# A change to a kernel

A Trainium2 kernel in raw Bass. Each change is traced through the code before it is run; then its result is given, and at the end why.

## The inputs

From the reference program:

~~~python
kernel_name = 'mk_gps_d1_gnn_r16_01db31'
~~~

The reference program's inputs, by name, type and shape:

~~~text
x: float32 [3125, 256]
src: int32 [53125]
dst: int32 [53125]
edge_weight: float32 [53125]
L0_gnn_W: float32 [256, 256]
L0_gnn_b: float32 [256]
L0_mix_Wq: float32 [256, 256]
L0_mix_Wk: float32 [256, 256]
L0_mix_Wv: float32 [256, 256]
L0_mix_Wm: float32 [256, 256]
L0_mix_W1: float32 [512, 512]
L0_mix_W2: float32 [512, 256]
L0_mix_g1: float32 [256]
L0_mix_b1: float32 [256]
L0_mix_g2: float32 [256]
L0_mix_b2: float32 [256]
L0_ffn_gate_w: float32 [256, 16]
L0_ffn_gate_b: float32 [16]
L0_ffn_w1: float32 [16, 256, 512]
L0_ffn_w2: float32 [16, 256, 512]
L0_ffn_w3: float32 [16, 512, 256]
~~~

## The kernel

This version passes the check below. Parts that the changes do not touch are left out, as marked.

~~~python
from contextlib import ExitStack
import concourse.bass as bass
from concourse import mybir
ALU = mybir.AluOpType
ACT = mybir.ActivationFunctionType
F32 = mybir.dt.float32
BF16 = mybir.dt.bfloat16
I32 = mybir.dt.int32
AX = mybir.AxisListType.X
DVE = (mybir.EngineType.DVE,)
PE = (mybir.EngineType.PE,)
SP = (mybir.EngineType.SP,)
P = 128
# ... lines 14 to 17 left out
def gps_layer(nc, x, src, dst, edge_weight, gnn_W, gnn_b, Wq, Wk, Wv, Wm, W1, W2, g1, b1, g2, b2,
# ... lines 19 to 25 left out
    NG = 13
    COLS = -(-E // P)
    GE = COLS // NG
    GT = GE
    LAST_ROW = E - (P - 1) * COLS
    BINS = NT
    CROSS = BINS - 1
    STEPS = GT + CROSS
    FIELDS = 3
    CH = 8
    CHUNKS = GE // CH
# ... lines 37 to 43 stand in the diff
    UNITS = GT // 2 + PAIRS
    HID = W1.shape[1]
    HC = HID // P
    NE = gate_w.shape[1]
    EH = ew1.shape[2]
    EHC = EH // P
    ETILES = (2 * N + NE * (P - 1)) // P
    HD = C // HEADS
# ... lines 52 to 58 stand in the diff
    with ExitStack() as ctx:
        def sb(name, shape, dt=F32):
            return ctx.enter_context(nc.sbuf_tensor(name, shape, dt))
        def sem(name):
            return ctx.enter_context(nc.semaphore(name))
        xnT = sb("xnT", [P, KC, NT * P])
# ... lines 65 to 68 left out
        ident = sb("ident", [P, P])
        iota = sb("iota", [P, P])
        iota_all = sb("iota_all", [P, NT * P])
        before = sb("before", [P, P])
        after = sb("after", [P, P])
        ones = sb("ones", [P, P])
# ... lines 75 to 92 left out
        slots = sb("slots", [P, 2, NT], I32)
        slot_parts = sb("slot_parts", [P, 2, 2, NT], I32)
        token = sb("token", [P, NT, 3])
        token_tile = sb("token_tile", [P, ETILES])
        token_of = sb("token_of", [P, ETILES], I32)
        gates = sb("gates", [P, 2, NT])
        owner = sb("owner", [1, ETILES], I32)
# ... lines 100 to 104 left out
        edge_i = sb("edge_i", [P, 2, COLS], I32)
        edge = sb("edge", [P, FIELDS, COLS])
        bin_f = edge_i[:, 1, :].bitcast(F32)
        in_bin = sb("in_bin", [P, BINS, GE])
        count = sb("count", [P, 1 + BINS * GE])
        in_tile = sb("in_tile", [P, CH, GT])
        record = [sb(f"record{k}", [P, CH, FIELDS, GT]) for k in range(2)]
        in_slot = [sb(f"in_slot{k}", [P, CH, P]) for k in range(2)]
        place_i = sb("place_i", [P, 3, GE], I32)
        place_f = sb("place_f", [P, GE])
# ... lines 115 to 127 stand in the diff
        def ring(width, slots_=U, start=None):
            if start is not None:
                at[0] = start
            a = arena[:, at[0]:at[0] + slots_ * width].rearrange("p (s c) -> p s c", c=width)
            at[0] += slots_ * width
            return a
# ... lines 134 to 136 left out
        assert at[0] <= 2 * GT * C
# ... lines 138 to 143 left out
        assert at[0] <= 2 * GT * C
# ... lines 145 to 155 left out
        assert e_end + NT * P <= 2 * GT * C
# ... lines 157 to 159 left out
        back_at = sb("back_at", [P, ETILES], I32)
# ... lines 161 to 169 left out
                n *= s
            a = arena[:, r_at[0]:r_at[0] + n]
            r_at[0] += n
            if len(shape) == 2:
                a = a.rearrange("p (a b) -> p a b", b=shape[1])
            return a if dt == F32 else a.bitcast(dt)
# ... lines 176 to 183 stand in the diff
        gnn_turned, gnnT_ready = sem("gnn_turned"), sem("gnnT_ready")
        xn_turned, xnT_kept, ky_made, y_kept, k_exp, k_ready = sem("xn_turned"), sem("xnT_kept"), sem("ky_made"), sem("y_kept"), sem("k_exp"), sem("k_ready")
        xk_added, xk_ready, kv_made, kvd_ready = sem("xk_added"), sem("xk_ready"), sem("kv_made"), sem("kvd_ready")
# ... lines 187 to 192 stand in the diff
        ring_att, ring_msg, ring_msgT, ring_msgT_sb = sem("ring_att"), sem("ring_msg"), sem("ring_msgT"), sem("ring_msgT_sb")
        ring_mm, ring_n1, ring_n1T, ring_n1T_sb = sem("ring_mm"), sem("ring_n1"), sem("ring_n1T"), sem("ring_n1T_sb")
        ring_h, ring_h_sb, ring_h2, ring_h2_read = sem("ring_h"), sem("ring_h_sb"), sem("ring_h2"), sem("ring_h2_read")
        ring_x1 = sem("ring_x1")
        ring_n3, n3_stored, ring_n3T, ring_n3T_sb, ring_gate, logits_made = sem("ring_n3"), sem("n3_stored"), sem("ring_n3T"), sem("ring_n3T_sb"), sem("ring_gate"), sem("logits_made")
        ring_var = [sem(f"ring_var{n}") for n in range(3)]
        ring_std = [sem(f"ring_std{n}") for n in range(3)]
        logits_neg, exp_ready, choice_counts, choice_prefix, slots_ready = sem("logits_neg"), sem("exp_ready"), sem("choice_counts"), sem("choice_prefix"), sem("slots_ready")
        etiles_made, row_numbers, tile_numbers = sem("etiles_made"), sem("row_numbers"), sem("tile_numbers")
        places_made, tokens_summed, tokens_ready = sem("places_made"), sem("tokens_summed"), sem("tokens_ready")
        e_weights = [sem(f"e_weights{s}") for s in range(WS)]
        e_rows = [sem(f"e_rows{s}") for s in range(WS)]
        e_turned, e_feat, e_h1, e_h2, e_silu, e_hidden, e_out, e_out_sb = (
            sem("e_turned"), sem("e_feat"), sem("e_h1"), sem("e_h2"), sem("e_silu"), sem("e_hidden"), sem("e_out"), sem("e_out_sb"))
        e_saved = [sem(f"e_saved{s}") for s in range(WS)]
        chosen_back, out_ready, out_written = [sem(f"chosen_back{i}") for i in range(TURNS)], sem("out_ready"), sem("out_written")
# ... lines 209 to 212 left out
        def tile_of(a, i, j):
            return a[:].rearrange("p (a b) c -> p a b c", b=U)[:, bass.ds(i, 1), j, :].rearrange("p a c -> p (a c)")
        def xnT_of(k, i, j):
            return xnT[:, k, :].rearrange("p (a b c) -> p a b c", b=U, c=P)[:, bass.ds(i, 1), j, :].rearrange("p a c -> p (a c)")
        def edges_of(a, g, k=None):
            first = g * GE + (0 if k is None else k * CH)
            return a[:, first:first + (GE if k is None else CH)]
        count_begin = count[:, 0:BINS * GE].rearrange("p (b c) -> p b c", c=GE)[:, :, 0]
        count_end = count[:, 1:1 + BINS * GE].rearrange("p (b c) -> p b c", c=GE)[:, :, GE - 1]
# ... lines 222 to 230 left out
        def _(sp):
            sp.sem_inc(n3_stored, 16)
# ... lines 233 to 241 left out
            for a, b in ((edge_i[:, 0, :], src), (edge_i[:, 1, :], dst), (edge[:, 2, :], edge_weight)):
# ... lines 243 to 281 left out
            def e_owner(q, s):
                return nc.values_load(owner[0:1, :].rearrange("p (a b) -> p a b", b=WS)[:, bass.ds(q, 1), s], engines=SP,
                                   min_val=0, max_val=NE - 1,
                                   skip_runtime_bounds_check_because="it is a minimum with NE - 1 of a count")
            def e_load_weights(e, s, kinds):
                for w, b, k in kinds:
                    sp.dma_start(w[s].rearrange("p (k n) -> p k n", k=k),
                                 b.rearrange("e (k p) n -> e p k n", p=P)[bass.ds(e, 1), :, :, :].rearrange("e p k n -> (e p) k n"))\
# ... lines 290 to 309 left out
            for i in range(TURNS):
                whole = U if i < TURNS - 1 else U - 1
                for c, to in ((0, back0[i]), (1, back1[i])):
                    first = (c * NT + i * U) * P
                    sp.dma_start(to[:, 0:whole, :], chosen_rows[first:first + whole * P, :].rearrange("(t p) c -> p t c", p=P)).then_inc(chosen_back[i], 16)
                    if whole < U:
                        first += whole * P
                        sp.dma_start(to[0:LAST, whole, :], chosen_rows[first:first + LAST, :]).then_inc(chosen_back[i], 16)
# ... lines 318 to 327 left out
        def _(act):
            for s in (ring_qexp, ring_msgT_sb, ring_n1T_sb, ring_h_sb, ring_n3T_sb, *ring_std):
                act.sem_inc(s, U)
            act.sem_inc(e_silu, 2)
            act.wait_ge(consts_ready, 1)
            def x_roots(i):
                own = slice(i * U, (i + 1) * U)
                act.wait_ge(var_ready, i + 1)
                act.activation(x_root[:, 0, own], x_stat[:, own, 7], ACT.Sqrt, bias=epsc[:, 0:1]).then_inc(std_ready, 1)
            def slot_hot(g, k):
                act.wait_ge(places_ready, g + 1)
                if g * CHUNKS + k >= 2:
                    act.wait_ge(reordered, g * CHUNKS + k - 1)
                for c in range(CH):
# ... lines 342 to 347 stand in the diff
                    act.wait_ge(xn_turned, t + 1)
                    act.activation(xnT[:, :, t * P:(t + 1) * P], bank[j][:, 0:C].rearrange("p (k c) -> p k c", k=KC), ACT.Copy)\
                        .then_inc(xnT_kept, 1)
            x_roots(0)
            x_roots(1)
            act.wait_ge(gnn_turned, 1)
            act.activation(wky[:, :, C:2 * C], bank[6][:, :].rearrange("p (k n) -> p k n", k=KC), ACT.Copy).then_inc(gnnT_ready, 1)
            keep_turned(0)
            x_roots(2)
            slot_hot(0, 0)
            slot_hot(0, 1)
            x_roots(3)
            slot_hot(0, 2)
            x_roots(4)
            slot_hot(0, 3)
            for i in range(TURNS):
                for j in range(U):
                    t = i * U + j
                    act.wait_ge(ky_made, t + 1)
                    if i >= 1:
                        act.wait_ge(k_ready, t - U + 1)
                    act.activation(k_neg[:, j, :], bank[j][:, 0:C], ACT.Relu, scale=-1.0)
                    if i >= 2 and j == 0:
                        act.wait_ge(y_stored[i % 2], 16 * (i // 2))
# ... lines 372 to 386 stand in the diff
                act.wait_ge(ring_qneg, ready(i * U + j))
                act.nop(nofuse=True)
                act.activation(neg[:, j, :], neg[:, j, :], ACT.Exp).then_inc(ring_qexp, 1)
            def copy_out(i, j, produced, b, to, done):
                act.wait_ge(produced, ready(i * U + j))
                act.nop(nofuse=True)
                act.activation(to, bank[b][:, 0:C], ACT.Copy).then_inc(done, 1)
# ... lines 394 to 410 left out
            def dense(i, past):
# ... lines 412 to 421 left out
                for j in range(U):
# ... lines 423 to 425 left out
                    if past is not None:
# ... lines 427 to 442 left out
            for c in range(2):
                act.wait_ge(etiles_made, c + 1)
                act.activation(numbered[:, c, :, 0, :], in_etile[:, c, :, :], ACT.Copy, scale=token[:, 0, 0:1]).then_inc(row_numbers, 1)
# ... lines 446 to 454 left out
        def _(pool):
            pool.memset(edge_i[96:P, :, LAST_ROW:COLS], 0)
            pool.memset(edge[96:P, 2, LAST_ROW:COLS], 0.0)
# ... lines 458 to 460 left out
            pool.memset(epsc[:, :], LN_EPS)
            pool.memset(ones[:, :], 1.0)
            pool.memset(ident[:, :], 0.0)
            pool.memset(before[:, :], 1.0)
            pool.memset(after[:, :], 1.0)
# ... lines 466 to 474 stand in the diff
            pool.affine_select(out=before[:, :], in_=before[:, :], compare_op=ALU.is_gt, fill=0.0, base=0,
                               pattern=[[1, P]], channel_multiplier=-1)
            pool.affine_select(out=after[:, :], in_=after[:, :], compare_op=ALU.is_gt, fill=0.0, base=0,
                               pattern=[[-1, P]], channel_multiplier=1)
# ... lines 479 to 484 stand in the diff
            pool.iota(token[:, :, 0], [[0, NT]], base=0, channel_multiplier=1, allow_small_or_imprecise_dtypes=True)
            for c in range(2):
                pool.iota(token[:, :, 1 + c], [[1, NT]], base=1 + c * NT, channel_multiplier=0, allow_small_or_imprecise_dtypes=True)
            pool.iota(spare_row[:, :], [[P, ETILES]], base=(2 * NT + 1) * P, channel_multiplier=1, allow_small_or_imprecise_dtypes=True)
            pool.wait_ge(biases_loaded, 32)
            pool.tensor_tensor(bias_row[:, 0, :], bias_row[:, 0, :], bias_row[:, 1, :], ALU.add)
            for i in range(TURNS):
                own = slice(i * U, (i + 1) * U)
                pool.wait_ge(xn_ready, i + 1)
                pool.tensor_tensor(agg[:, own, :], agg[:, own, :], xn[:, own, :], ALU.add)
                pool.drain()
                pool.tensor_tensor(agg[:, own, :], agg[:, own, :], bias_row[:, 0, :].unsqueeze(1).to_broadcast([P, U, C]), ALU.add)
            pool.drain().then_inc(base_ready, 1)
            def gather(g):
                h = g % 2
                pool.wait_ge(list_ready, g + 1)
                if g >= 2:
                    pool.wait_ge(met, (g - 1) * STEPS)
                for t in range(GT):
                    pool.indirect_dma_start(rows[h][:, t, :], None, y_rows,
                                            bass.IndirectOffsetOnAxis(ap=gather_i[h][:, t:t + 1], axis=0)).then_inc(gathered[h][t // GC], 16)
# ... lines 506 to 508 left out
            for g in range(NG):
                gather(g)
            for c in range(2):
                pool.wait_ge(etiles_made, c + 1)
                pool.tensor_tensor(numbered[:, c, :, 1, :], in_etile[:, c, :, :],
                                   token[:, :, 1 + c].unsqueeze(2).to_broadcast([P, NT, ETILES]), ALU.mult).then_inc(tile_numbers, 1)
            def e_gather(n):
                pool.indirect_dma_start(e_x[:, n % WS, :], None, n3_rows, bass.IndirectOffsetOnAxis(ap=token_of[:, n:n + 1], axis=0))\
                    .then_inc(e_rows[n % WS], 16)
            def e_save(n):
                pool.wait_ge(e_out_sb, n + WS + 1)
                pool.indirect_dma_start(chosen_rows, bass.IndirectOffsetOnAxis(ap=back_at[:, n:n + 1], axis=0), e_y[:, n % WS, :], None)\
# ... lines 521 to 531 left out
        def _(pe):
            for s in (ring_q, ring_att, ring_msgT, ring_mm, ring_n1T, ring_h, ring_h2, ring_n3T):
                pe.sem_inc(s, U)
            for s in (e_turned, e_h1, e_h2, e_out):
                pe.sem_inc(s, 2)
            def turn(j, a, b=None):
                for k in range(KC):
                    last = pe.transpose(bank[j if b is None else b][:, k * P:(k + 1) * P], a[:, j, k * P:(k + 1) * P], ident[:, :])
                return last
            def project(j, w, n):
                for k in range(KC):
                    last = pe.matmul(bank[j][:, 0:n], feat[:, j, k * P:(k + 1) * P], w[:, k, 0:n],
                                     start=(k == 0), stop=(k == KC - 1))
                return last
            pe.wait_ge(consts_ready, 1)
# ... lines 547 to 556 stand in the diff
                pe.wait_ge(slot_hot_ready, g * CHUNKS + k + 1)
                if k == 0:
                    pe.matmul(bins_of_tiles, ones[0:BINS, :], meets[:, :], start=True, stop=True)
                for c in range(CH):
# ... lines 561 to 566 stand in the diff
                    t = i * U + j
                    if i >= 1:
                        pe.wait_ge(k_ready, t - U + 1)
                        pe.wait_ge(y_kept, t - U + 1)
                    for k in range(KC):
                        last = pe.transpose(bank[j][:, k * P:(k + 1) * P], xn[:, t, k * P:(k + 1) * P], ident[:, :])
# ... lines 573 to 580 left out
            def sum_xk(i):
                for j in range(U):
# ... lines 583 to 588 left out
                    for m in range(KC):
                        last = pe.matmul(bank[6][:, m:m + 1], keys_of[0:tokens, j, m * P:(m + 1) * P], ones[0:tokens, 0:1],
# ... lines 591 to 594 left out
            for m in range(KC):
                for k in range(KC):
                    last = pe.transpose(bank[6][:, k * C + m * P:k * C + (m + 1) * P], gnn_raw[:, m, k * P:(k + 1) * P], ident[:, :])
            last.then_inc(gnn_turned, 1)
            turn_xn(0)
            pe.wait_ge(gnnT_ready, 1)
            for i in range(TURNS):
                project_ky(i)
                if i == 0:
# ... lines 604 to 609 stand in the diff
                sum_xk(i)
                if i >= 1:
                    reorder(1, i - 1)
            pe.wait_ge(xk_ready, 1)
            for m in range(KC):
                for k in range(KC):
                    last = pe.matmul(bank[6][:, (m + 1) * P:(m + 2) * P], XK[:, k, m * P:(m + 1) * P], wv[:, k, m * P:(m + 1) * P],
                                     start=(k == 0), stop=(k == KC - 1))
            last.then_inc(kv_made, 1)
# ... lines 619 to 624 stand in the diff
                        pe.wait_ge(gathered[h][t // GC], 16 * GC * (g // 2 + 1))
                    pe.wait_ge(hot_ready, n + 1)
                    if t % 2 == 0 and g * UNITS + t // 2 >= RING:
# ... lines 628 to 640 stand in the diff
                    pe.wait_ge(hot_ready, n + 1)
                    if b % 2 == 0:
                        pe.wait_ge(evicted, evictions_before(g, unit))
                    pe.matmul(bank_of(g, unit)[:, (b % 2) * C:(b % 2 + 1) * C], hot[:, n % HOTS, :],
                              rows[h][:, bass.ds(row_of[b], 1), :].rearrange("p t c -> p (t c)"),
                              start=True, stop=True).then_inc(met, 1)
                    if g + 2 < NG and b in (2, 10, 18):
                        reorder(g + 2, (b + 6) // 8)
            for g in range(NG):
                add_up(g)
            pe.wait_ge(weights_loaded, 16 * 11)
            pe.wait_ge(evicted, NG * EVICTS)
# ... lines 653 to 708 left out
            def dense(i, past):
                for j in range(U):
                    query(i, j)
                if past is not None:
# ... lines 713 to 721 left out
                for j in range(U):
# ... lines 723 to 725 left out
                    if past is not None:
# ... lines 727 to 739 left out
            pe.matmul(bank[7][:, 32:32 + NE], ones[:, :], tiny[:, 0, 0:NE], start=True, stop=True).then_inc(choice_prefix, 1)
# ... lines 741 to 749 left out
            def e_turn(n, q, s):
# ... lines 751 to 754 left out
                for k in range(KC):
                    last = pe.transpose(bank[4 + h][:, k * P:(k + 1) * P], e_x[:, s, k * P:(k + 1) * P], ident[:, :])
# ... lines 757 to 794 left out
        def _(dve):
            for s in (ring_qneg, ring_qelu, ring_msg, ring_n1, ring_h2_read, ring_x1, ring_n3, *ring_var):
                dve.sem_inc(s, U)
            dve.sem_inc(logits_made, 1)
            for s in (e_feat, e_hidden):
                dve.sem_inc(s, 2)
            dve.sem_inc(e_out_sb, WS)
# ... lines 802 to 809 left out
            def x_norm(i):
                dve.wait_ge(std_ready, i + 1)
                own = slice(i * U, (i + 1) * U)
                dve.reciprocal(x_root[:, 1, own], x_root[:, 0, own])
                dve.drain()
                for t in range(i * U, (i + 1) * U):
                    last = dve.tensor_scalar(xn[:, t, :], agg[:, t, :], x_stat[:, t, 6:7], x_root[:, 1, t:t + 1],
                                             ALU.subtract, ALU.mult)
                last.then_inc(xn_ready, 1)
            def count_bins(g):
                dve.tensor_tensor(in_bin[:, :, :], edges_of(bin_f, g).unsqueeze(1).to_broadcast([P, BINS, GE]),
                                  iota[:, 0:BINS].unsqueeze(2).to_broadcast([P, BINS, GE]), ALU.is_equal)
                dve.drain()
                flat = in_bin[:, :, :].rearrange("p b c -> p (b c)")
                dve.tensor_tensor_scan(count[:, 1:1 + BINS * GE], flat, flat, 0.0, ALU.add, ALU.max).then_inc(counts_ready, 1)
            def find_places(g):
                dve.wait_ge(prefix_ready, g + 1)
                places = count[:, 1:1 + BINS * GE].rearrange("p (b c) -> p b c", c=GE)
                dve.scalar_tensor_tensor(places, cross_before.unsqueeze(2).to_broadcast([P, BINS, GE]), -1.0, places,
                                         ALU.add, ALU.add)
                dve.tensor_copy(ends[:, :], ends_col)
                dve.drain()
                dve.tensor_tensor(places, places, in_bin[:, :, :], ALU.mult)
                dve.tensor_scalar(meets[:, :], tile_start[:, :], ends[:, 0:1], None, ALU.is_ge)
                dve.drain()
                with nc.allow_low_precision(reason="each sum is one whole number and zeros"):
                    dve.tensor_reduce(place_i[:, 0, :], places.rearrange("p b c -> p c b"), AX, ALU.add)
# ... lines 837 to 840 left out
                dve.tensor_scalar(place_f[:, :], place_i[:, 2, :], -1.0, None, ALU.mult).then_inc(places_ready, 1)
            def make_records(g, k):
                own = slice(k * CH, (k + 1) * CH)
                dve.drain()
                dve.tensor_tensor(in_tile[:, :, :], place_i[:, 1, own].unsqueeze(2).to_broadcast([P, CH, GT]),
                                  iota[:, 0:GT].unsqueeze(1).to_broadcast([P, CH, GT]), ALU.is_equal)
                dve.drain()
                if g * CHUNKS + k >= 2:
                    dve.wait_ge(reordered, g * CHUNKS + k - 1)
                for f in range(FIELDS):
                    last = dve.tensor_tensor(record[k % 2][:, :, f, :], in_tile[:, :, :],
                                             edges_of(edge[:, f, :], g, k).unsqueeze(2).to_broadcast([P, CH, GT]), ALU.mult)
                last.then_inc(record_ready, 1)
            def make_list(g):
                h = g % 2
                field = [in_order[:, f * GT:(f + 1) * GT] for f in range(FIELDS)]
# ... lines 857 to 876 stand in the diff
                    dve.wait_ge(k_exp, t + 1)
                    if i >= 1:
                        dve.wait_ge(xk_added, t - U + 1)
                    dve.scalar_tensor_tensor(keys_of[:, j, :], bank[j][:, 0:C], 0.0, k_neg[:, j, :], ALU.max, ALU.add).then_inc(k_ready, 1)
            x_stats(0)
            dve.wait_ge(edges_loaded, 96)
            dve.tensor_copy(edge[:, 0, :], edge_i[:, 0, :])
            dve.tensor_copy(edge[:, 1, :], edge_i[:, 1, :])
# ... lines 885 to 899 left out
            x_norm(2)
            make_records(0, 2)
            x_stats(4)
            x_norm(3)
            make_records(0, 3)
# ... lines 905 to 912 stand in the diff
            make_records(1, 1)
            make_records(1, 2)
            keys(3)
# ... lines 916 to 929 stand in the diff
                dve.wait_ge(evicted, g * EVICTS + t)
                dve.tensor_tensor(own, bank_of(g, t // 2)[:, (t % 2) * C:(t % 2 + 1) * C], own, ALU.add).then_inc(evicted, 1)
            def evict_pair(g, a):
                own = agg[:, 2 * a + 1:2 * a + 3, :].rearrange("p t c -> p (t c)")
# ... lines 934 to 968 stand in the diff
                        evict_pair(g, b // 2)
                    if g + 2 < NG and b in (3, 11):
# ... lines 971 to 979 stand in the diff
                        dve.tensor_scalar(KV[:, m, 0:P], bank[6][:, (m + 1) * P:(m + 2) * P], 1.0 / N, None, ALU.mult)
                        dve.tensor_copy(KV[:, m, P:P + 1], bank[6][:, m:m + 1])
                    dve.drain()
                    for a in range(HPC):
                        own = slice(a * HD, (a + 1) * HD)
                        dve.tensor_copy(KVd[own, :, a * HD:(a + 1) * HD], KV[own, :, a * HD:(a + 1) * HD])
                        dve.tensor_copy(KVd[own, :, P + a:P + a + 1], KV[own, :, P:P + 1])
                    dve.drain().then_inc(kvd_ready, 1)
            dve.drain()
            def queries(i):
                for j in range(U + 2):
# ... lines 991 to 994 left out
                    if j >= 2:
# ... lines 996 to 998 left out
                        dve.scalar_tensor_tensor(wide[:, t, 0:C], bank[t][:, 0:C], 0.0, neg[:, t, :], ALU.max, ALU.add).then_inc(ring_qelu, 1)
            def messages(i):
                for j in range(U + 2):
                    if j >= 2:
                        t = j - 2
                        both = bank[t][:, 0:KC * (P + HPC)].rearrange("p (m c) -> p m c", m=KC)
                        for m in range(KC):
                            last = dve.scalar_tensor_tensor(
                                tok[:, t, m * P:(m + 1) * P].rearrange("p (a d) -> p a d", a=HPC),
                                both[:, m, 0:P].rearrange("p (a d) -> p a d", a=HPC), float(N),
                                tiny[:, 1, (t % 2) * KC * HPC + m * HPC:(t % 2) * KC * HPC + (m + 1) * HPC].unsqueeze(2)
                                .to_broadcast([P, HPC, HD]), ALU.mult, ALU.mult)
                        last.then_inc(ring_msg, 1)
                    if 1 <= j < U + 1:
                        t = j - 1
                        zs = slice((t % 2) * KC * HPC, (t % 2 + 1) * KC * HPC)
                        dve.reciprocal(tiny[:, 1, zs], tiny[:, 0, zs])
                    if j < U:
# ... lines 1017 to 1020 left out
                        dve.tensor_scalar(z, both[:, :, P:P + HPC], ATT_EPS, None, ALU.add)
                    dve.drain()
            def layer_norm(n, i, produced, source, result):
                for j in range(U + 2):
                    if j < U:
                        if produced is not None:
# ... lines 1027 to 1039 left out
            def plain(n, source, to, done, wait=None):
                def result(j):
                    t = j - 1
                    if 0 <= t < U:
                        if wait is not None:
                            wait(t)
                        dve.tensor_scalar(to[:, t, :], source(t), stat[:, n, t, 6:7], stat[:, n, t, 9:10], ALU.subtract, ALU.mult)\
                            .then_inc(done, 1)
                return result
            def residual(i):
                def result(j):
                    if 1 <= j < U + 1:
                        t = j - 1
                        dve.scalar_tensor_tensor(tok[:, t, :], bank[t][:, 0:C], stat[:, 1, t, 6:7], g2r[:, :], ALU.subtract, ALU.mult)\
                            .then_inc(ring_h2_read, 1)
                    if j >= 2:
                        t = j - 2
                        dve.scalar_tensor_tensor(tile_of(agg, i, t), tok[:, t, :], stat[:, 1, t, 9:10], tile_of(agg, i, t), ALU.mult, ALU.add)\
                            .then_inc(ring_x1, 1)
                return result
            def last_norm_and_gate(i):
# ... lines 1061 to 1068 left out
                dve.tensor_tensor(logits[:, :, :].rearrange("p (a b) e -> p a b e", b=U)[:, bass.ds(i, 1), :, :]
                                  .rearrange("p a b e -> p (a b) e"),
                                  bank[7][:, 0:U * NE].rearrange("p (b e) -> p b e", b=U),
                                  gate_row[:, :].unsqueeze(1).to_broadcast([P, U, NE]), ALU.add).then_inc(logits_made, 1)
            def dense(i, past):
# ... lines 1074 to 1077 left out
                if past is not None:
# ... lines 1079 to 1089 left out
            pick, first, total = routing(NT), routing(NT), routing(NT)
            iota_e = iota[:, 0:NE].unsqueeze(1).to_broadcast([P, NT, NE])
# ... lines 1092 to 1097 left out
            dve.tensor_reduce(total, logits[:, :, :], AX, ALU.add)
# ... lines 1099 to 1101 left out
            dve.tensor_tensor(logits[:, :, :], logits[:, :, :], wide_of(total), ALU.mult)
            dve.drain()
            for c, chosen in ((0, hot1), (1, hot2)):
# ... lines 1105 to 1108 left out
                dve.scalar_tensor_tensor(cand, cand, float(NE), iota_e, ALU.mult, ALU.add)
# ... lines 1110 to 1112 left out
                dve.tensor_tensor(chosen, iota_e, wide_of(pick), ALU.is_equal)
                dve.drain()
                if c == 0:
                    dve.scalar_tensor_tensor(logits[:, :, :], hot1, -2.0, logits[:, :, :], ALU.mult, ALU.add)
                    dve.drain()
            dve.tensor_tensor(total, gates[:, 0, :], gates[:, 1, :], ALU.add)
# ... lines 1119 to 1121 left out
            for c in range(2):
                dve.tensor_tensor(gates[:, c, :], gates[:, c, :], total, ALU.mult)
# ... lines 1124 to 1126 left out
            dve.tensor_tensor(cand, hot1, hot2, ALU.add)
            dve.drain()
            dve.tensor_tensor(taken, cand.rearrange(by_expert), valid[:, :].unsqueeze(1).to_broadcast([P, NE, NT]), ALU.mult)
# ... lines 1130 to 1132 left out
            dve.tensor_tensor_scan(run[:, 1:1 + NE * NT], flat, flat, 0.0, ALU.add, ALU.max)
# ... lines 1134 to 1138 left out
            tiles_i = routing(NE, dt=I32)
            dve.tensor_scalar(tiles_i, bank[7][:, 32:32 + NE], float(P - 1), None, ALU.add)
# ... lines 1141 to 1145 left out
            dve.tensor_tensor_scan(tiny[:, 2, 0:NE], tiny[:, 1, 0:NE], tiny[:, 1, 0:NE], 0.0, ALU.add, ALU.max)
# ... lines 1147 to 1149 left out
            dve.scalar_tensor_tensor(tiny[:, 3, 0:NE], tiny[:, 3, 0:NE], float(P), begin, ALU.mult, ALU.subtract)
            dve.drain()
            dve.tensor_tensor(tiny[:, 3, 0:NE], bank[7][:, 0:NE], tiny[:, 3, 0:NE], ALU.add)
            dve.drain()
            spot = run[:, 0:NE * NT].rearrange("p (e t) -> p e t", t=NT)
            dve.tensor_tensor(spot, spot, tiny[:, 3, 0:NE].unsqueeze(2).to_broadcast([P, NE, NT]), ALU.add)
            dve.drain()
            for c, chosen in ((0, hot1), (1, hot2)):
                dve.tensor_tensor(taken, spot, chosen.rearrange(by_expert), ALU.mult)
                dve.drain()
                dve.tensor_reduce(first, taken.rearrange("p e t -> p t e"), AX, ALU.add)
                dve.drain()
                dve.tensor_copy(slots[:, c, :], first)
                dve.drain()
            over = routing(ETILES, NE)
            dve.tensor_tensor(over[0:1], tiny[0:1, 2, 0:NE].unsqueeze(1).to_broadcast([1, ETILES, NE]),
                              iota[0:1, 0:ETILES].unsqueeze(2).to_broadcast([1, ETILES, NE]), ALU.is_le)
            dve.drain()
            last_of = routing(ETILES)
            dve.tensor_reduce(last_of[0:1], over[0:1], AX, ALU.add)
            dve.drain()
            dve.tensor_scalar(last_of[0:1], last_of[0:1], float(NE - 1), None, ALU.min)
# ... lines 1172 to 1177 left out
            for part, to, n, done in ((1, in_etile, ETILES, etiles_made), (0, in_place, P, places_made)):
                for c in range(2):
                    dve.tensor_tensor(to[:, c, :, :], slot_parts[:, part, c, :].unsqueeze(2).to_broadcast([P, NT, n]),
                                      iota[:, 0:n].unsqueeze(1).to_broadcast([P, NT, n]), ALU.is_equal).then_inc(done, 1)
            dve.wait_ge(tokens_summed, 1)
            dve.tensor_scalar(token_tile[:, :], bank[6][:, ETILES:2 * ETILES], -1.0, None, ALU.add)
            dve.drain()
            dve.scalar_tensor_tensor(token_tile[:, :], token_tile[:, :], float(P), bank[6][:, 0:ETILES], ALU.mult, ALU.add)
            dve.drain()
            dve.tensor_scalar(second[:, :], token_tile[:, :], float(NT * P), -float(NT * P), ALU.is_ge, ALU.mult)
            dve.drain()
            dve.tensor_tensor(second[:, :], second[:, :], token_tile[:, :], ALU.add)
# ... lines 1190 to 1193 left out
            dve.tensor_tensor(unused[:, :], unused[:, :], spare_row[:, :], ALU.mult)
            dve.drain()
            dve.tensor_tensor(back_at[:, :], unused[:, :], token_tile[:, :], ALU.add)
# ... lines 1197 to 1202 left out
            def e_gated(n, h):
# ... lines 1204 to 1207 left out
                dve.tensor_tensor(e_hid[:, h, :], bank[2 + h][:, :], e_act[:, h, :], ALU.mult).then_inc(e_hidden, 1)
            def e_result(n, q, s):
                dve.wait_ge(e_out, n + 3)
                if q is not None:
# ... lines 1212 to 1234 left out
            for i in range(TURNS):
                dve.wait_ge(chosen_back[i], 32 if i < TURNS - 1 else 64)
                for c, a in ((0, back0[i]), (1, back1[i])):
                    for j in range(U):
                        t = i * U + j
                        done = dve.scalar_tensor_tensor(agg[:, t, :], a[:, j, :], gates[:, c, t:t + 1], agg[:, t, :], ALU.mult, ALU.add)
# ... lines 1241 to 1264 left out
~~~

## The check

Each version is built for the chip and then run in the instruction-level simulator with its race detector on. The run must end, and the outputs must be finite and agree with the reference within bounds. A version can fail by a data race, a semaphore race, a deadlock, NaN or inf, wrong values, a read of memory that it has not written, or a refusal by the build. The simulator fills memory that was never written with NaN and refuses most reads of bytes that still belong to an earlier tile.

## Change 1, to the kernel above

~~~diff
--- before.py
+++ after.py
@@ -37,7 +37,6 @@
     GC = 4
     HOTS = 8
     LEAD = 4
-    MLOAD = 16
     PAIRS = CROSS // 2
     EVICTS = GT + PAIRS
     RING = 4
@@ -52,7 +51,7 @@
     HPC = P // HD
     WS = 4
     assert NT == U * TURNS and GE * NG == COLS and 0 < LAST_ROW <= COLS and ETILES % WS == 0
-    assert GE % CH == 0 and GT % GC == 0 and GT % MLOAD == 0 and CROSS % 2 == 0 and CROSS <= 32
+    assert GE % CH == 0 and GT % GC == 0 and CROSS % 2 == 0 and CROSS <= 32
     y_rows = nc.dram_tensor("y_rows", [N, C], F32).ap()
     n3_rows = nc.dram_tensor("n3_rows", [N, C], F32).ap()
     chosen_rows = nc.dram_tensor("chosen_rows", [(2 * NT + ETILES) * P, C], F32).ap()
@@ -115,13 +114,16 @@
         ends = sb("ends", [BINS, 1])
         tile_start = sb("tile_start", [BINS, GT])
         meets = sb("meets", [BINS, GT])
-        start_i = sb("start_i", [1, 3, CROSS], I32)
+        start_i = sb("start_i", [2 * GT, 4, CROSS], I32)
+        tile_no = sb("tile_no", [2 * GT, 1])
+        listT = sb("listT", [2 * GT, P])
+        met_first = sb("met_first", [2 * GT, 2, CROSS])
+        picked = [sb(f"picked{h}", [P, 2, CROSS]) for h in range(2)]
         bin_of = [sb(f"bin_of{h}", [1, GT], I32) for h in range(2)]
         cross_row = [sb(f"cross_row{h}", [1, CROSS], I32) for h in range(2)]
-        cross_col = [sb(f"cross_col{h}", [1, CROSS], I32) for h in range(2)]
         gather_i = [sb(f"gather_i{h}", [P, GT], I32) for h in range(2)]
-        node = [sb(f"node{h}", [P, GT + 1]) for h in range(2)]
-        weight = [sb(f"weight{h}", [P, GT + 1]) for h in range(2)]
+        listed = [sb(f"listed{h}", [P, 2, GT]) for h in range(2)]
+        node, weight = [a[:, 0, :] for a in listed], [a[:, 1, :] for a in listed]
         node_in_bin = [sb(f"node_in_bin{h}", [P, GT]) for h in range(2)]
         hot = sb("hot", [P, HOTS, P])
         at = [0]
@@ -176,8 +178,9 @@
         psum = ctx.enter_context(nc.psum_tensor("psum", [P, 8 * 512], F32))
         bank = [psum[:, i * 512:(i + 1) * 512] for i in range(8)]
         cross_before, ends_col, ends_row, bins_of_tiles, in_order = (
-            bank[7][:, 0:BINS], bank[7][0:BINS, 32:33], bank[7][0:1, 40:40 + BINS], bank[7][:, 72:72 + GT],
+            bank[7][:, 0:BINS], bank[7][0:BINS, 32:33], bank[7][0:2 * GT, 40:40 + BINS], bank[7][:, 72:72 + GT],
             bank[7][:, 128:128 + FIELDS * GT])
+        turned_list, picked_list = bank[7][0:2 * GT, 256:256 + P], bank[7][:, 384:384 + 2 * CROSS]
         edges_padded, edges_loaded, weights_loaded, first_weights, zero_pad = sem("edges_padded"), sem("edges_loaded"), sem("weights_loaded"), sem("first_weights"), sem("zero_pad")
         consts_ready, var_ready, std_ready, xn_ready, y_stored = sem("consts_ready"), sem("var_ready"), sem("std_ready"), sem("xn_ready"), [sem(f"y_stored{h}") for h in range(2)]
         x_loaded = [sem(f"x_loaded{i}") for i in range(TURNS)]
@@ -187,6 +190,8 @@
         base_ready, biases_loaded = sem("base_ready"), sem("biases_loaded")
         counts_ready, prefix_ready, record_ready, reordered, list_ready = sem("counts_ready"), sem("prefix_ready"), sem("record_ready"), sem("reordered"), sem("list_ready")
         hot_ready, met, evicted = sem("hot_ready"), sem("met"), sem("evicted")
+        list_kept, list_turned, listT_kept, list_picked, picks_kept = (
+            sem("list_kept"), sem("list_turned"), sem("listT_kept"), sem("list_picked"), sem("picks_kept"))
         gathered = [[sem(f"gathered{h}_{q}") for q in range(GT // GC)] for h in range(2)]
         places_ready, slot_hot_ready = sem("places_ready"), sem("slot_hot_ready")
         ring_q, ring_qneg, ring_qexp, ring_qelu = sem("ring_q"), sem("ring_qneg"), sem("ring_qexp"), sem("ring_qelu")
@@ -342,6 +347,9 @@
                     act.activation(in_slot[k % 2][:, c, :], iota[:, :], ACT.Abs, bias=place_f[:, k * CH + c:k * CH + c + 1])
                 act.drain()
                 act.activation(in_slot[k % 2][:, :, :], in_slot[k % 2][:, :, :], ACT.Relu, scale=-1.0, bias=1.0).then_inc(slot_hot_ready, 1)
+            def keep_list(g):
+                act.wait_ge(list_turned, g + 1)
+                act.activation(listT[:, :], turned_list, ACT.Copy).then_inc(listT_kept, 1)
             def keep_turned(i):
                 for j in range(U):
                     t = i * U + j
@@ -372,15 +380,19 @@
                     act.activation(y_ring[:, (i % 2) * U + j, :], bank[j][:, C:2 * C], ACT.Copy).then_inc(y_kept, 1)
                     act.drain()
                     act.activation(k_neg[:, j, :], k_neg[:, j, :], ACT.Exp, scale=-1.0).then_inc(k_exp, 1)
+                if i == 1:
+                    keep_list(0)
                 if i + 1 < TURNS:
                     keep_turned(i + 1)
                 if i >= 1:
                     slot_hot(1, i - 1)
             act.wait_ge(xk_added, NT)
             act.activation(XK[:, :, :], bank[5][:, :].rearrange("p (k c) -> p k c", k=KC), ACT.Copy).then_inc(xk_ready, 1)
-            for g in range(2, NG):
-                for k in range(CHUNKS):
-                    slot_hot(g, k)
+            for g in range(NG - 1):
+                keep_list(g + 1)
+                if g + 2 < NG:
+                    for k in range(CHUNKS):
+                        slot_hot(g + 2, k)
             act.wait_ge(weights_loaded, 16 * 11)
             act.wait_ge(evicted, NG * EVICTS)
             def q_exp(i, j):
@@ -466,9 +478,7 @@
             pool.memset(valid[:, :], 1.0)
             pool.memset(KVd[:, :, :], 0.0)
             pool.memset(count[:, 0:1], 0.0)
-            for h in range(2):
-                pool.memset(node[h][:, GT:GT + 1], 0.0)
-                pool.memset(weight[h][:, GT:GT + 1], 0.0)
+            pool.memset(met_first[:, :, :], 0.0)
             pool.drain()
             pool.affine_select(out=ident[:, :], in_=ident[:, :], compare_op=ALU.not_equal, fill=1.0, base=0,
                                pattern=[[-1, P]], channel_multiplier=1)
@@ -479,6 +489,9 @@
             pool.affine_select(out=valid[:, NT - 1:NT], in_=valid[:, NT - 1:NT], compare_op=ALU.is_gt, fill=0.0, base=LAST,
                                pattern=[[0, 1]], channel_multiplier=-1)
             pool.iota(iota[:, :], [[1, P]], base=0, channel_multiplier=0, allow_small_or_imprecise_dtypes=True)
+            for f in range(2):
+                pool.iota(tile_no[f * GT:(f + 1) * GT, :], [[0, 1]], base=0, channel_multiplier=1, allow_small_or_imprecise_dtypes=True)
+                pool.drain()
             pool.iota(tile_start[:, :], [[P, GT]], base=0, channel_multiplier=0, allow_small_or_imprecise_dtypes=True)
             pool.drain().then_inc(consts_ready, 1)
             pool.iota(iota_all[:, :], [[1, NT * P]], base=0, channel_multiplier=0, allow_small_or_imprecise_dtypes=True)
@@ -547,10 +560,10 @@
             def prefix(g):
                 pe.wait_ge(counts_ready, g + 1)
                 if g >= 1:
-                    pe.wait_ge(list_ready, g)
+                    pe.wait_ge(picks_kept, g)
                 pe.matmul(cross_before, before[:, :], count_end, start=True, stop=False)
                 pe.matmul(cross_before, after[:, :], count_begin, start=False, stop=True)
-                pe.matmul(ends_row, ones[:, 0:1], count_end, start=True, stop=True)
+                pe.matmul(ends_row, ones[:, 0:2 * GT], count_end, start=True, stop=True)
                 pe.matmul(ends_col, count_end, ones[:, 0:1], start=True, stop=True).then_inc(prefix_ready, 1)
             def reorder(g, k):
                 pe.wait_ge(record_ready, g * CHUNKS + k + 1)
@@ -561,6 +574,14 @@
                     last = pe.matmul(in_order, in_slot[k % 2][:, c, :], record[k % 2][:, c, :, :].rearrange("p f t -> p (f t)"),
                                      start=(k == 0 and c == 0), stop=(k == CHUNKS - 1 and c == CH - 1))
                 last.then_inc(reordered, 1)
+            def turn_list(g):
+                pe.wait_ge(list_kept, g + 1)
+                pe.transpose(turned_list, listed[g % 2][:, :, :].rearrange("p f t -> p (f t)"), ident[:, :]).then_inc(list_turned, 1)
+            def pick_list(g):
+                pe.wait_ge(listT_kept, g + 1)
+                pe.wait_ge(list_ready, g + 1)
+                pe.matmul(picked_list, listT[:, :], met_first[:, :, :].rearrange("p f b -> p (f b)"), start=True, stop=True)\
+                    .then_inc(list_picked, 1)
             def turn_xn(i):
                 pe.wait_ge(xn_ready, i + 1)
                 for j in range(U):
@@ -604,6 +625,8 @@
                     for k in range(CHUNKS):
                         reorder(0, k)
                 if i == 1:
+                    turn_list(0)
+                    pick_list(0)
                     prefix(1)
                 if i + 1 < TURNS:
                     turn_xn(i + 1)
@@ -619,6 +642,9 @@
             def add_up(g):
                 h = g % 2
                 pe.wait_ge(list_ready, g + 1)
+                _, row_of = nc.values_load_multi_w_load_instructions(
+                    cross_row[h][0:1, :], engines=PE, min_val=0, max_val=GT - 1,
+                    skip_runtime_bounds_check_because="tiles are clipped when the list is made")
                 for t in range(GT):
                     n = g * STEPS + t
                     if t % GC == 0:
@@ -628,13 +654,14 @@
                         pe.wait_ge(evicted, evictions_before(g, t // 2))
                     pe.matmul(bank_of(g, t // 2)[:, (t % 2) * C:(t % 2 + 1) * C], hot[:, n % HOTS, :], rows[h][:, t, :],
                               start=True, stop=True).then_inc(met, 1)
-                    if g + 2 < NG and t == 12:
+                    if g + 1 < NG and t == 6:
+                        turn_list(g + 1)
+                    if g + 1 < NG and t == 9:
+                        pick_list(g + 1)
+                    if g + 2 < NG and t == 13:
                         prefix(g + 2)
                     if g + 2 < NG and t == 28:
                         reorder(g + 2, 0)
-                _, row_of = nc.values_load_multi_w_load_instructions(
-                    cross_row[h][0:1, :], engines=PE, min_val=0, max_val=GT - 1,
-                    skip_runtime_bounds_check_because="tiles are clipped when the list is made")
                 for b in range(CROSS):
                     n = g * STEPS + GT + b
                     unit = GT // 2 + b // 2
@@ -857,20 +884,32 @@
                 dve.wait_ge(reordered, (g + 1) * CHUNKS)
                 dve.drain()
                 dve.tensor_copy(gather_i[h][:, :], field[1])
-                dve.tensor_copy(node[h][:, 0:GT], field[0])
-                dve.tensor_copy(weight[h][:, 0:GT], field[2])
+                dve.tensor_copy(listed[h][:, :, :], in_order.rearrange("p (f t) -> p f t", f=FIELDS)[:, 0:3:2, :])
                 dve.tensor_copy(bin_of[h][:, :], bins_of_tiles[0:1, :])
                 dve.tensor_copy(start_i[:, 0, :], ends_row[:, 0:CROSS])
                 dve.drain()
-                dve.scalar_tensor_tensor(node_in_bin[h][:, :], bins_of_tiles, -float(P), node[h][:, 0:GT], ALU.mult, ALU.add)
+                dve.scalar_tensor_tensor(node_in_bin[h][:, :], bins_of_tiles, -float(P), node[h], ALU.mult, ALU.add)\
+                    .then_inc(list_kept, 1)
                 dve.tensor_scalar(start_i[:, 1, :], start_i[:, 0, :], 7, None, ALU.arith_shift_right)
                 dve.tensor_scalar(start_i[:, 2, :], start_i[:, 0, :], P - 1, None, ALU.bitwise_and)
                 dve.drain()
                 dve.tensor_scalar(start_i[:, 2, :], start_i[:, 2, :], 0.0, float(GT), ALU.is_equal, ALU.mult)
-                dve.tensor_scalar(cross_row[h][:, :], start_i[:, 1, :], float(GT - 1), None, ALU.min)
-                dve.drain()
-                dve.tensor_tensor(cross_col[h][:, :], start_i[:, 1, :], start_i[:, 2, :], ALU.max)
-                dve.drain().then_inc(list_ready, 1)
+                dve.tensor_scalar(cross_row[h][:, :], start_i[0:1, 1, :], float(GT - 1), None, ALU.min)
+                dve.drain()
+                dve.tensor_tensor(start_i[:, 3, :], start_i[:, 1, :], start_i[:, 2, :], ALU.max)
+                dve.drain()
+                for f in range(2):
+                    own = slice(f * GT, (f + 1) * GT)
+                    dve.tensor_scalar(met_first[own, f, :], start_i[own, 3, :], tile_no[own, 0:1], None, ALU.is_equal)
+                dve.drain()
+            def bins_named(g):
+                _, its_bin = nc.values_load_multi_w_load_instructions(
+                    bin_of[g % 2][0:1, :], engines=DVE, min_val=0, max_val=BINS - 1,
+                    skip_runtime_bounds_check_because="a tile's first edge lies in a bin")
+                return its_bin
+            def keep_picked(g):
+                dve.wait_ge(list_picked, g + 1)
+                dve.tensor_copy(picked[g % 2][:, :, :], picked_list.rearrange("p (f b) -> p f b", f=2)).then_inc(picks_kept, 1)
             def keys(i):
                 for j in range(U):
                     t = i * U + j
@@ -905,8 +944,10 @@
             x_norm(4)
             keys(0)
             make_list(0)
+            dve.sem_inc(list_ready, 1)
             count_bins(1)
             keys(1)
+            keep_picked(0)
             find_places(1)
             make_records(1, 0)
             keys(2)
@@ -916,14 +957,16 @@
             make_records(1, 3)
             keys(4)
             make_list(1)
+            first_bins = bins_named(0)
+            dve.sem_inc(list_ready, 1)
             def hot_row(g, t):
                 n = g * STEPS + t
                 dve.tensor_scalar(hot[:, n % HOTS, :], iota[:, :], node_in_bin[g % 2][:, t:t + 1], weight[g % 2][:, t:t + 1],
                                   ALU.is_equal, ALU.mult).then_inc(hot_ready, 1)
-            def hot_cross(g, b, col):
+            def hot_cross(g, b):
                 n = g * STEPS + GT + b
-                dve.tensor_scalar(hot[:, n % HOTS, :], iota_all[:, (b + 1) * P:(b + 2) * P], node[g % 2][:, bass.ds(col, 1)],
-                                  weight[g % 2][:, bass.ds(col, 1)], ALU.is_equal, ALU.mult).then_inc(hot_ready, 1)
+                dve.tensor_scalar(hot[:, n % HOTS, :], iota_all[:, (b + 1) * P:(b + 2) * P], picked[g % 2][:, 0, b:b + 1],
+                                  picked[g % 2][:, 1, b:b + 1], ALU.is_equal, ALU.mult).then_inc(hot_ready, 1)
             def evict_row(g, t, its_bin):
                 own = agg[:, bass.ds(its_bin, 1), :].rearrange("p t c -> p (t c)")
                 dve.wait_ge(met, g * STEPS + (t | 1) + 1)
@@ -934,35 +977,28 @@
                 dve.wait_ge(met, g * STEPS + GT + 2 * a + 2)
                 dve.wait_ge(evicted, g * EVICTS + GT + a)
                 dve.tensor_tensor(own, bank_of(g, GT // 2 + a), own, ALU.add).then_inc(evicted, 1)
-            def add_up(g):
-                h = g % 2
+            def add_up(g, its_bin):
                 if g == 0:
                     for t in range(LEAD):
                         hot_row(g, t)
                 for t in range(GT):
-                    if t % MLOAD == 0:
-                        _, its_bin = nc.values_load_multi_w_load_instructions(
-                            bin_of[h][0:1, t:t + MLOAD], engines=DVE, min_val=0, max_val=BINS - 1,
-                            skip_runtime_bounds_check_because="a tile's first edge lies in a bin")
-                    if t == GT - LEAD:
-                        _, col_of = nc.values_load_multi_w_load_instructions(
-                            cross_col[h][0:1, :], engines=DVE, min_val=0, max_val=GT,
-                            skip_runtime_bounds_check_because="tiles are clipped when the list is made")
                     if t + LEAD < GT:
                         hot_row(g, t + LEAD)
                     else:
-                        hot_cross(g, t + LEAD - GT, col_of[t + LEAD - GT])
-                    evict_row(g, t, its_bin[t % MLOAD])
+                        hot_cross(g, t + LEAD - GT)
+                    evict_row(g, t, its_bin[t])
+                    if g + 1 < NG and t == 10:
+                        keep_picked(g + 1)
                     if g + 2 < NG:
                         if t == 2:
                             count_bins(g + 2)
-                        if t == 16:
+                        if t == 17:
                             find_places(g + 2)
                         if t in (22, 26):
                             make_records(g + 2, (t - 22) // 4)
                 for b in range(CROSS):
                     if b + LEAD < CROSS:
-                        hot_cross(g, b + LEAD, col_of[b + LEAD])
+                        hot_cross(g, b + LEAD)
                     elif g + 1 < NG:
                         hot_row(g + 1, b + LEAD - CROSS)
                     if b % 2 == 1:
@@ -971,9 +1007,15 @@
                         make_records(g + 2, 2 + b // 8)
                 if g + 2 < NG:
                     make_list(g + 2)
+                if g + 1 < NG:
+                    its_bin = bins_named(g + 1)
+                if g + 2 < NG:
+                    dve.sem_inc(list_ready, 1)
+                return its_bin
             dve.wait_ge(base_ready, 1)
+            its_bin = first_bins
             for g in range(NG):
-                add_up(g)
+                its_bin = add_up(g, its_bin)
                 if g == 0:
                     dve.wait_ge(kv_made, 1)
                     for m in range(KC):
~~~

### Trace

1. Hunks in order.
- MLOAD and its assert go.
- `start_i` grows to [2*GT, 4, CROSS]. `tile_no`, `listT`, `met_first` and `picked[2]` are new. `cross_col` goes. `node`/`weight` become views of `listed[h]`.
- `ends_row` takes 2*GT partitions. `turned_list` and `picked_list` join bank 7. Five semaphores are added.
- ACT gains `keep_list`, and its later loop is reshaped.
- Pool clears `met_first` and fills `tile_no`.
- PE: `prefix` waits on `picks_kept`; `turn_list`/`pick_list` are new; the `cross_row` load moves up; `prefix(g+2)` moves from t 12 to 13.
- DVE: `make_list` is rewritten; `bins_named` and `keep_picked` are new; `list_ready` rises by `sem_inc`; `find_places` moves from t 16 to 17.

2. Sizes. The t == 28 step, the multiple of 16 and the four chunks fit GT = 32, CHUNKS = 4. Five turns with banks 0..4 give U = 5, NT = BINS = 25, CROSS = 24. Bank 7 columns: 0:25, 32, 40:65, 72:104, 128:224, 256:384, 384:432. Nothing overlaps, and all lie below 512. The added semaphores are few, and SBUF growth is about 1 KiB per partition.

3. Does the algebra replace the dynamic column? The transpose puts tile t, field f in row f*32+t of `listT`. `met_first[own, f, :]` is 1 where `start_i[own, 3, :]` equals `tile_no`; the other half stays zero from the memset. The [64,128] by [64,48] matmul gives `picked[p,f,b]` = listed[p,f,col_b]. For col 32 no row matches and the result is 0, 0, which is what the old spare column held. `in_order[...][:, 0:3:2, :]` picks fields 0 and 2: node and weight. The algebra agrees.

4. Who writes the 64 rows of `start_i`? `ones[:, 0:2 * GT]` as the stationary operand makes 64 equal rows in `ends_row`; the copy fills plane 0, then planes 1, 2 and 3, with drains between dependent steps. `cross_row` reads `start_i[0:1, 1, :]` after a drain. For f = 1, the output, input and scalar all start at partition 32, one quadrant. `tile_no` is filled in two 32-partition iotas from base 0; the second needs channels counted from the operand's start. The Trainium skill does not say how iota counts them; the base 0 in both shows that intent, and no line contradicts it.

5. Accumulation bits: does a new start=True in bank 7 cut `in_order` in mid-group? Startup order is reorder(0,0..3), then turn_list(0), pick_list(0), prefix(1), then reorder(1,0..3). In add_up(g), turn_list(g+1) is at 6, pick_list(g+1) at 9, prefix(g+2) at 13, reorder(g+2,0) at 28, and the rest at b = 2, 10, 18. The next turn_list comes in the following add_up. The PSUM page of the Trainium skill says such a clear loses bits and not data; no group is open at any of these points, so finished sums survive.

6. Bank 7 collisions. `list_kept` rides on the last bank 7 read of `make_list` (the `bins_of_tiles` operand), so turn_list starts after it. ACT reads after `list_turned`; pick_list waits `listT_kept`. `keep_picked` waits `list_picked`; prefix waits `picks_kept`. prefix(1) needs 1, given by keep_picked(0); prefix(g+2) needs g+2, given by keep_picked(g+1). DVE next reads the bank in find_places, after `prefix_ready`. Each PE write has its wait.

7. Buffer reuse. `listT` is rewritten after list_turned g+2, which PE raises after pick_list(g); matmuls complete in order. `met_first` for g+2 is written at the end of add_up(g), after keep_picked(g+1) waited for the matmul that read it; make_list(1) follows keep_picked(0). `listed[h]` has been transposed long before make_list(g+2). `picked[h]` is read and written on DVE alone. Its last trip is the thinnest: keep_picked(12) in add_up(11) is followed by no drain before hot_cross(12,0). Between them stand evict_row waits on `evicted`, all but the first met by a later DVE instruction's completion, and that queue is strict FIFO.

8. Startup deadlock? PE at i = 1 does project_ky(1), then turn_list(0) waits for make_list(0), which needs only reorder(0,3). ACT finishes its i = 1 tiles, then keep_list(0). DVE raises list_ready to 1, runs keys(1) on ACT work that precedes keep_list(0), then keep_picked(0). prefix(1) and turn_xn(2) follow. No cycle.

9. Main loop, g = 0. PE at t 9 needs listT_kept 2, from ACT after XK, whose inputs precede it. DVE at t 10 first runs evict_row(10), needing met 12; PE tiles 10 and 11 need hot_row(11), issued at DVE t 7, and evictions of tiles 2 and 3. PE at t 13 needs picks_kept 2, reached at DVE t 10. DVE at t 17 needs prefix_ready. Last trips: g = 11 runs turn, keep and pick for 12; g = 12 none. ACT's range(NG - 1) gives 13 keep_lists with the first. All counts end at 13.

10. Is `dve.sem_inc(list_ready, 1)` after `dve.drain()` unsafe? The skill warns that a sequencer increment after a plain engine instruction may fire early. Here a drain stands directly before it, or before the register loads; that page says drain waits for the engine to go fully idle. Totals: 0, 1, then g = 0..10 give 13, from one engine. `bin_of` and `cross_row` were drained before their loads. make_list(g+2) overwrites the parity of g, not the g+1 row that `bins_named(g+1)` loads.

11. Registers. DVE holds 32 bins at once, where a batch of 16 overlapped 24 columns at t = 28 before. PE carries 24 rows across the row loop. Peak need looks comparable with before, though the allocator is not printed; this is the leftover build risk.

12. No step met a fault. The riskiest new access is PE and ACT touching bank 7 beside DVE's list reads, closed by `.then_inc(list_kept, 1)`, the `listT_kept` wait and `pe.wait_ge(picks_kept, g)`. The forecast is a pass, with residual doubt over register pressure, the iota base and the bare increment after a drain.

Verdict before the run: it passes the check (chance of passing: 79 in 100).

### Result

The version passed the check. It also gave the right result on a Trainium2 chip.

## Why change 1 passed

A near version failed with a data race:

~~~text
RaceCondition: Serialization hazard (Pool instruction with Q7 core 2 writing SBUF partitions 32-47 then Pool instruction with Q7 core 0 writing SBUF partitions 32-47): the earlier instruction is Pool instruction #22 and engine Pool is only synchronized with Pool instructions through #16 when the current instruction issues; two Q7 cores both reading, or both writing, the same 16 SBUF partitions at the same time can corrupt data and hang the Pool engine (seen on trn2 hardware). Make the Pool engine wait for the earlier instruction's completion before it issues the current one.
Earlier instruction:
[cut]
~~~

From that version to this one:

~~~diff
--- before.py
+++ after.py
@@ -492,4 +492,5 @@
             for f in range(2):
                 pool.iota(tile_no[f * GT:(f + 1) * GT, :], [[0, 1]], base=0, channel_multiplier=1, allow_small_or_imprecise_dtypes=True)
+                pool.drain()
             pool.iota(tile_start[:, :], [[P, GT]], base=0, channel_multiplier=0, allow_small_or_imprecise_dtypes=True)
             pool.drain().then_inc(consts_ready, 1)
~~~

The easiest place to break is the Pool set-up. `pool.iota(iota[:, :], ...)` starts at partition 0 over 128 partitions, so core 2 writes partitions 32-47. In the second trip, `tile_no[f * GT:(f + 1) * GT, :]` starts at partition 32, and there core 0 writes 32-47, because the cores are counted from the operand's start (settled fact).

Nothing in Pool program order holds the cores together. The GPSIMD page of the Trainium skill says consecutive Pool instructions are no barrier between Q7 cores. The message gives the rule for two writes: two cores on the same 16 partitions at once can corrupt data and hang the engine, even where, as here, the tensors differ.

The added `pool.drain()` in the loop's first trip stands between `iota` and the second `tile_no` write. Its second trip separates that write from `tile_start`, which starts again at partition 0 but covers only 25 partitions, so those two share none.

The near version lacks only this line. Its message, core 2 then core 0 on partitions 32-47, fits that pair. The earlier instruction is likely the `iota` fill, since the message prints only #22. The first `tile_no` write covers partitions 0-31 and cannot be the core 2 side.

The rest holds through `list_kept`, `list_turned`, `listT_kept`, `list_picked` and `picks_kept`, which order the added bank 7 accesses.

The trace in hindsight. The forecast was right, but the deciding drain was never examined. Step 4 reached the two `tile_no` fills and asked only about the channel base; it did not ask which core writes partitions 32-47 or quote the `pool.drain()` beside them. Step 12 put the greatest risk in bank 7. Steps 5 to 9 do close the accumulation, bank 7, reuse and deadlock risks, and their counts stand on recount. Step 4's iota base was a guess from intent, step 9 relies on the left-out `evictions_before`, and step 11 on an unprinted allocator. The pass settles these in the result: values right, build accepted. The increments after a drain also held, in the simulator and on the chip.

To carry over. When a change adds a Pool instruction whose operand starts at a nonzero partition, map its Q7 cores from that start and compare with the neighbouring Pool instructions on the same 16 partitions, even for different tensors. A wait or drain must separate any two whose cores differ and which both read, or both write, those partitions.
